# A change to a kernel

A Trainium2 kernel in raw Bass. Each change is traced through the code before it is run; then its result is given, and at the end why.

## The inputs

From the reference program:

~~~python
kernel_name = 'mk_recurrent_d2_jaxref_r8_dc5f8d'
~~~

The reference program's inputs, by name, type and shape:

~~~text
L0_attn_x: float32 [2, 1024, 128]
L0_attn_WQ: float32 [128, 128]
L0_attn_WK: float32 [128, 128]
L0_attn_WV: float32 [128, 128]
L0_attn_WO: float32 [128, 128]
L0_ffn_gate: float32 [128, 8]
L0_ffn_experts_w1: float32 [8, 128, 512]
L0_ffn_experts_w2: float32 [8, 512, 128]
L0_ffn_experts_w3: float32 [8, 128, 512]
L1_attn_W_omega: float32 [128, 128]
L1_attn_b_omega: float32 [128]
L1_attn_log_scale: float32 [128]
L1_attn_ln_gamma: float32 [512]
L1_attn_ln_beta: float32 [512]
L1_attn_W1: float32 [256, 512]
L1_attn_b1: float32 [256]
L1_attn_W2: float32 [128, 256]
L1_attn_b2: float32 [128]
L1_ffn_router_w: float32 [128, 8]
L1_ffn_w0_kernel: float32 [8, 128, 688]
L1_ffn_w1_kernel: float32 [8, 128, 688]
L1_ffn_wo_kernel: float32 [8, 688, 128]
~~~

## The kernel

This version passes the check below. Parts that the changes do not touch are left out, as marked.

~~~python
from contextlib import ExitStack
import numpy as np
import concourse.bass as bass
from concourse import mybir
ALU = mybir.AluOpType
ACT = mybir.ActivationFunctionType
F32 = mybir.dt.float32
BF16 = mybir.dt.bfloat16
I32 = mybir.dt.int32
I16 = mybir.dt.int16
AX_X = mybir.AxisListType.X
P = 128
B, S, D = 2, 1024, 128
T = B * S
NT = T // P
H, DK = 16, 8
HG = 4
NG = B * (H // HG)
QT = S // P
E = 8
# ... lines 21 to 26 left out
G1, C1 = 8, 64
# ... lines 28 to 38 left out
SCALE = float(DK) ** -0.5
C_ID, C_UP, C_LT, C_SEL, C_K128, C_BLK, C_SLOT, C_DUMP = 0, 128, 256, 384, 392, 408, 448, 576
C_GRP = 608
C_W = 624
# ... lines 43 to 58 left out
    half, kt = STAGES[stage]
# ... lines 60 to 64 left out
        for half in range(2 if i >= QT // 2 else 1):
# ... lines 66 to 74 left out
POSITION_STEPS = 22
SPREAD_BANK = (1, 3, 0, 2)
SCATTER_AT, SCATTER_EVERY = 3 * EXP_UNITS + 20, 3
# ... lines 78 to 84 stand in the diff
    steps, due = [], []
    def count(step):
        steps.append(step)
# ... lines 88 to 92 left out
        for half in range(2):
# ... lines 94 to 110 left out
def all_plans():
    stream = maxima_stream()
    place = [0, 0]
    def maxima(upto):
        part = []
# ... lines 116 to 164 left out
def build(nc, x, WQ, WK, WV, WO, gate, w1, w2, w3, WomT, b_om, log_scale, gamma, beta, W1T, b1, W2T, b2,
# ... lines 166 to 174 left out
    with ExitStack() as ctx:
        def sb(name, shape, dt=F32):
            return ctx.enter_context(nc.sbuf_tensor(name, shape, dt))
        def sem(name):
            return ctx.enter_context(nc.semaphore(name))
        C = sb("C", [P, C_W])
        ident = C[:, C_ID:C_ID + P]
        bc = sb("bc", [P, 4, P], BF16)
        ident_b, upper_b, before_b, ones_b = (bc[:, i, :] for i in range(4))
        ones_d = sb("ones_d", [P, P])
# ... lines 185 to 187 left out
        xn = rows[0][:, :, 0:D]
# ... lines 189 to 194 left out
        rt = sb("rt", [P, 11, NT, E])
        rs = sb("rs", [P, 8, NT])
        sel_b = sb("sel_b", [P, 2, NT, E], BF16)
        cmp = sb("cmp", [P, NB0 * E])
# ... lines 199 to 202 left out
        AW, MW = 101 * 256, 66 * 256
        arena = sb("arena", [P, AW + MW])
        def region(at, words, dt=F32):
            a = arena[:, at:at + words]
            return a if dt is F32 else a.bitcast(dt)
# ... lines 208 to 225 left out
        A2 = AW
# ... lines 227 to 243 left out
        pscale = region(A2 + 2048, 1024)
        rpos = region(A2 + 3072, 1024)
        yb1 = region(A2, 4 * 512).rearrange("p (s m d) -> p s m d", s=4, m=4)
        WomT_sb = region(12288, 128)
        W1g = region(12416, 1024).rearrange("p (c o) -> p c o", c=4)
# ... lines 249 to 252 left out
              [region(13824 + s * 2144 + 2 * H1, HT * D).rearrange("p (k d) -> p k d", k=HT)] for s in range(2)]
        hT1 = region(18112, 2 * HT * 512).rearrange("p (s k c) -> p s k c", s=2, k=HT)
# ... lines 255 to 261 stand in the diff
        vecs = sb("vecs", [P, 16])
        ctxT = region(0, 8192).rearrange("p (c t) -> p c t", c=4)
        tmpA = region(8192, 2048)
        tmpB = region(10240, 2048)
        cosT = region(A2 + 8192, 2048)
        sinT = region(A2 + 10240, 2048)
        h1g = region(8192, 4096).rearrange("p (o t) -> p o t", o=2)
        banks = ctx.enter_context(nc.psum_tensor("banks", [P, 8, 512], F32))
        psE = banks[:, 0:4, :].rearrange("p (s a) c -> p s (a c)", s=2)
        psM = banks[:, 4:6, :]
        psO = banks[:, 6:8, :].rearrange("p a c -> p (a c)")
# ... lines 273 to 275 left out
        turned_in, mixed = banks[:, 4, 0:P], banks[:, 5, 0:D]
        names = """sum_ps sum_sb ld_const bc_done rows_in half_ready sqrt0_in sqrt0_out ld_spread stacked_done sel_ps sel_a sel_d ld_proj ld_moe0 ld_posr ld_L1 pads_in pads1_in xn_ready xT_ps xT_sb proj_ps
            p1_done rem_done v_ps v_sb ld_gate lg_ps lg_sb selb_ready pre_ps pre_sb routed
            m_ready m_free e_ready e_free pv_done o_evac turned mp_ready mrow_ready
            aT_ps aT_sb s_ps rows_ready scattered blkpos_ready a_ps a_sb g_ps u_ps
            sg_done hid_done w1_now w3_now y_ps y_done f_done gated ew_free om_ps om_done
# ... lines 282 to 288 stand in the diff
        qk_store = [sem(f"qk_store{i}") for i in range(B)]
        slot_in = [sem(f"slot_in{i}") for i in range(3)]
# ... lines 291 to 298 left out
        def chain(eng, name):
            count = [0]
            def link(ins):
                count[0] += 1
# ... lines 303 to 312 stand in the diff
                sp.dma_start(x_in[:, QT * b:QT * b + QT, :], x_t[:, QT * b:QT * b + QT, :]).then_inc(ld_x[b], 16)
            sp.dma_start(C[:, :], consts).then_inc(Z["ld_const"], 16)
# ... lines 315 to 321 left out
            for s in range(3):
                for rows_at, o, value in ((slice(KR, P), 0, 0), (slice(KR, TALL), 1, 0), (slice(TALL, P), 1, 2)):
                    sp.dma_start(fill[rows_at, s, :, o, :],
                                 bass.AP(spread_rows.tensor, (3 * HG * DK + value) * 2 * HG * KR,
                                         [[0, rows_at.stop - rows_at.start], [0, HG], [1, S]])).then_inc(Z["rows_in"], 16)
            sp.wait_ge(Z["gate_zero"], 1)
# ... lines 328 to 349 left out
            def load_block(c, j):
                sp.dma_start(xb0[:, c, :], xs0[bass.ds(j * P, P), :]).then_inc(xb_in[c], 16)
# ... lines 352 to 366 left out
            def load_results():
# ... lines 368 to 370 left out
                for c in range(2):
                    tiles = slice(8 * c, 8 * c + 8)
                    sp.dma_start(ya[:, tiles, :], ys[0][c * S:(c + 1) * S, :].rearrange("(n p) d -> p n d", p=P)).then_inc(ld_y[c], 16)
                    sp.dma_start(yb[:, tiles, :], ys[0][T + c * S:T + (c + 1) * S, :].rearrange("(n p) d -> p n d", p=P)).then_inc(ld_y[c], 16)
                sp.dma_start(x1, x_t).then_inc(Z["ld_posr"], 16)
            for g in range(NG):
                if g == EXPERTS_AT[0] + 1:
                    sp.dma_start(vecs[:, 0:1], b_om.rearrange("(p o) -> p o", o=1)).then_inc(Z["ld_vecs"], 16)
                    sp.dma_start(vecs[:, 1:2], log_scale.rearrange("(p o) -> p o", o=1)).then_inc(Z["ld_vecs"], 16)
# ... lines 380 to 385 stand in the diff
                    sp.wait_ge(Z["rows_in"], 16 * 9)
                for half in range(2):
# ... lines 388 to 403 left out
                                 w2.rearrange("e (k p) h -> p e k h", p=P)).then_inc(Z["ld_moe0"], 16)
                elif g == 4:
# ... lines 406 to 418 stand in the diff
                s = e % 2
                if e >= 2:
                    sp.wait_ge(Z["g1_ps"], HT * (e - 1))
# ... lines 422 to 430 left out
            for e in range(E):
                load_expert(e)
                if e == 3:
                    sp.wait_ge(Z["scattered"], 16 * 4 * NT)
                    sp.dma_start(dest, dest1[0:SLOTS1, :].rearrange("(p j) o -> p (j o)", p=P)).then_inc(Z["dest_in"], 16)
            for s in range(4):
                sp.wait_ge(y1_out[s], 64 * (E // 4))
            for c in range(2):
                tiles = slice(8 * c, 8 * c + 8)
                sp.dma_start(ya[:, tiles, :], ys[1][c * S:(c + 1) * S, :].rearrange("(n p) d -> p n d", p=P)).then_inc(ld_y1[c], 16)
                sp.dma_start(yb[:, tiles, :], ys[1][T + c * S:T + (c + 1) * S, :].rearrange("(n p) d -> p n d", p=P)).then_inc(ld_y1[c], 16)
            for i, (t0, t1) in enumerate(((0, 4), (4, 8), (8, 12), (12, 14), (14, 16))):
                sp.wait_ge(Z["x2_done"], i + 1)
                sp.dma_start(out_t[:, t0:t1, :], x1[:, t0:t1, :]).then_inc(Z["out_done"], 16)
            sp.wait_ge(Z["out_done"], 16 * 5)
        @block.gpsimd
        def _(pool):
# ... lines 448 to 495 left out
        def _(act):
# ... lines 497 to 512 left out
            for c in range(4):
                cols = slice(512 * c, 512 * c + 512)
                for v in (2 * c, 2 * c + 1):
                    part = (parts_q, parts_k)[v % 2]
# ... lines 517 to 520 left out
                for v in (2 * c, 2 * c + 1):
                    part = (parts_q, parts_k)[v % 2]
# ... lines 523 to 537 left out
            def x_copy(c, j):
# ... lines 539 to 541 left out
                act.copy(xT0[:, c % 2, :], turned_in).then_inc(Z["a_sb"], 1)
# ... lines 543 to 548 left out
            def gather_w3(c, j):
# ... lines 550 to 553 left out
                act.copy(w_now[:, c % 2, 1, :], w3_sb[:, bass.ds(e * 512, 512)]).then_inc(Z["w3_now"], 1)
            def experts0():
                act.wait_ge(Z["ld_moe0"], 48)
                act.wait_ge(Z["blkpos_ready"], 1)
# ... lines 558 to 563 left out
                with act.Fori(0, (NB0 - 3) // 2) as i:
                    for c in range(2):
                        gather_w3(c + 1, 2 * i + c + 3)
# ... lines 567 to 572 stand in the diff
            act.wait_ge(qk_store[0], 64)
            act.wait_ge(qk_store[1], 64)
            e = 0
            for k in range(NG + 1):
                for step in PLANS[k]:
                    if step[0] == "exp":
                        _, stage, heads = step
# ... lines 580 to 584 left out
                        act.activation(Pr[:, r % 4, heads[0]:heads[-1] + 1, 0:n],
                                       ring_e[e % 3][:, 0:len(heads) * n].rearrange("p (j c) -> p j c", j=len(heads)), ACT.Exp,
                                       scale=SCALE).then_inc(Z["e_free"], 1)
                        e += 1
                    elif step[0] == "counts":
                        act.wait_ge(Z["gates_d"], 1)
                        act.activation(rs[:, 3, :], rs[:, 2, :], ACT.Exp).then_inc(Z["gates_exp"], 1)
                    elif step[0] == "evac":
                        _, g, half = step
                        act.wait_ge(Z["pv_done"], NS * g + (NS if half else QT // 2))
                        if g >= 1:
                            act.wait_ge(Z["turned"], 2 * (g - 1) + half + 1)
                        act.copy(OT[:, 512 * half:512 * half + 512], O).then_inc(Z["o_evac"], 1)
                    elif step[0] == "experts0":
# ... lines 599 to 604 stand in the diff
            for c in range(2, 4):
# ... lines 606 to 619 stand in the diff
                    act.wait_ge(Z["hid1_done"], HT * e + k - 1)
                act.activation(act1[HP[k], k % 2, :], psE[0:HS[k][1], k % 2, 0:512],
                               ACT.Gelu_apprx_tanh).then_inc(Z["act1_done"], 1)
            for e in range(E):
                for k in range(HT):
                    gelu1(e, k)
                    if (e, k) == (2, 1):
                        act.wait_ge(Z["phi_ready"], 1)
                        act.activation(sinT, tmpB, ACT.Sin).then_inc(Z["sin_done"], 1)
                        act.activation(tmpA, tmpB, ACT.Abs).then_inc(Z["abs_ready"], 1)
                    elif (e, k) == (3, 1):
                        act.wait_ge(Z["abs_ready"], 1)
                        act.activation(cosT, tmpA, ACT.Sin, bias=vecs[:, 13:14], scale=-1.0).then_inc(Z["trig_done"], 1)
# ... lines 633 to 638 left out
                    elif (e, k) == (6, 5):
                        act.wait_ge(Z["sum_in"], 2)
                        act.activation(tmpB, ctxT[:, 3, :], ACT.Square).then_inc(Z["sq_done"], 1)
                    elif (e, k) == (7, 1):
                        act.wait_ge(Z["sum_ps"], 1)
                        act.copy(sums[:, 0, :], psO[:, 0:512]).then_inc(Z["sum_sb"], 1)
            act.wait_ge(Z["sum_ps"], 2)
            act.copy(sums[:, 1, :], psO[:, 512:1024]).then_inc(Z["sum_sb"], 1)
# ... lines 647 to 659 left out
        def _(dve):
# ... lines 661 to 673 left out
            def norm_rows(b):
# ... lines 675 to 679 left out
                for n in range(QT * b, QT * b + QT):
                    ins = dve.tensor_scalar(xn[:, n, :], x1[:, n, :], mv[:, n, 0:1], rstd[:, 2, n:n + 1],
                                            ALU.subtract, ALU.mult)
                    if n % 4 == 3:
                        ins.then_inc(Z["xn1_ready"], 1)
# ... lines 685 to 697 left out
            def refine(tiles):
                var, sq, inv, t = (rstd[:, i, tiles] for i in range(4))
                link(dve.reciprocal(inv, sq))
                link(dve.tensor_tensor(t, inv, inv, ALU.mult))
                link(dve.tensor_tensor(t, t, var, ALU.mult))
                link(dve.tensor_scalar(t, t, -0.5, 1.5, ALU.mult, ALU.add))
                link(dve.tensor_tensor(inv, inv, t, ALU.mult))
# ... lines 705 to 711 stand in the diff
                link(dve.tensor_tensor(t, onehot, values, ALU.mult))
                link(dve.tensor_reduce(dst, t, AX_X, ALU.add))
            R = [rt[:, i, :, :] for i in range(11)]
            r_ = [rs[:, i, :] for i in range(8)]
            tileS = [C[:, C_DUMP:C_DUMP + NT], C[:, C_DUMP + NT:C_DUMP + 2 * NT]]
            dve.memset(gate_sb[:, :, :], 0.0).then_inc(Z["gate_zero"], 1)
# ... lines 718 to 750 left out
            for c in range(4):
                cols = slice(512 * c, 512 * c + 512)
                for v in (2 * c, 2 * c + 1):
                    part = (parts_q, parts_k)[v % 2]
# ... lines 755 to 760 left out
                for v in (2 * c, 2 * c + 1):
                    part = (parts_q, parts_k)[v % 2]
# ... lines 763 to 803 left out
                yield dve.tensor_tensor(sel_b[:, 0, :, :], R[2], R[3], ALU.add).then_inc(Z["selb_ready"], 1)
                yield dve.tensor_tensor(r_[2], r_[1], r_[0], ALU.subtract).then_inc(Z["gates_d"], 1)
# ... lines 806 to 850 left out
                yield dve.tensor_scalar(blk_e[:, :], blk_f[:, 3, :], float(E - 1), None, ALU.min).then_inc(Z["blkpos_ready"], 1)
# ... lines 852 to 872 left out
            def experts0():
                dve.wait_ge(Z["ld_moe0"], 48)
                dve.wait_ge(Z["e_ready"], EXP_UNITS * EXPERTS_AT[0])
                dve.wait_ge(Z["blkpos_ready"], 1)
# ... lines 877 to 894 left out
            def combine(sem_, value, c):
                tiles = slice(8 * c, 8 * c + 8)
                dve.wait_ge(sem_, value)
                dve.tensor_tensor(ya[:, tiles, :], ya[:, tiles, :], yb[:, tiles, :], ALU.add).then_inc(Z["f_done"], 1)
            def finish(layer, c):
                tiles = slice(4 * c, 4 * c + 4)
# ... lines 901 to 906 stand in the diff
            def unit_ready():
                dve.wait_ge(Z["m_ready"], unit + 1)
                return ring_m[unit % 4]
            for k in range(-1, NG + 1):
                for step in PLANS[k]:
                    if step[0] == "p1":
                        _, g, heads, i, half = step
                        n = min(512, (i + 1) * P - 512 * half)
                        ps = unit_ready()
                        part = mpart[:, :, :].rearrange("p (j i) h -> p j i h", j=HG)[:, heads[0]:heads[-1] + 1, i, half]
# ... lines 917 to 923 left out
                        ins.then_inc(Z["m_free"], 1)
                        unit += 1
                    elif step[0] == "logits":
                        c = step[1]
                        ps = unit_ready()
                        dve.tensor_copy(rt[:, 0, 4 * c:4 * c + 4, :], ps[:, 0:4 * E].rearrange("p (n e) -> p n e", e=E)).then_inc(Z["lg_sb"], 1)
                        dve.wait_ge(Z["lg_sb"], c + 1)
                        dve.sem_inc(Z["m_free"], 1)
# ... lines 932 to 939 left out
                        dve.tensor_copy(R[6], ps[:, 256:384].rearrange("p (n e) -> p n e", e=E)).then_inc(Z["pre_sb"], 1)
                        dve.wait_ge(Z["pre_sb"], 1)
                        dve.sem_inc(Z["m_free"], 1)
                        unit += 1
                    elif step[0] == "negmax":
                        _, g, half = step
# ... lines 946 to 954 left out
                    elif step[0] == "maxrow":
                        _, g, half = step
# ... lines 957 to 961 left out
                        dve.sem_inc(Z["m_free"], 1)
                        unit += 1
                    elif step[0] == "turn":
                        _, g, half = step
# ... lines 966 to 978 left out
                    elif step[0] == "attn_turn":
                        c = step[1]
                        dve.tensor_copy(attnT0[:, 512 * c:512 * c + 512], unit_ready()).then_inc(Z["aT0_sb"], 1)
                        dve.wait_ge(Z["aT0_sb"], c + 1)
                        dve.sem_inc(Z["m_free"], 1)
                        unit += 1
                    elif step[0] == "attn_out":
                        c = step[1]
                        dve.tensor_copy(s_sb[:, 4 * c:4 * c + 4, :], unit_ready().rearrange("p (n d) -> p n d", d=D)).then_inc(Z["m_free"], 1)
                        unit += 1
                    elif step[0] == "finish":
                        if step[1] == 0:
                            dve.wait_ge(Z["m_free"], unit)
# ... lines 992 to 995 left out
                    elif step[0] == "x_turn":
                        c = step[1]
                        dve.tensor_copy(xnT[:, 512 * c:512 * c + 512], unit_ready()).then_inc(Z["xT0_sb"], 1)
                        dve.wait_ge(Z["xT0_sb"], c + 1)
                        dve.sem_inc(Z["m_free"], 1)
                        unit += 1
# ... lines 1002 to 1007 stand in the diff
                dve.wait_ge(Z["gated"], 2)
                dve.wait_ge(Z["s_ps"], c - 1)
                link(dve.tensor_tensor(ya[:, tiles, :], ya[:, tiles, :], psM[:, c % 2, :].rearrange("p (n d) -> p n d", d=D), ALU.mult))
                link(dve.tensor_tensor(x1[:, tiles, :], x1[:, tiles, :], ya[:, tiles, :], ALU.add))
            norm_moments(1)
            norm_rows(1)
# ... lines 1014 to 1048 stand in the diff
            dve.wait_ge(Z["om_ps"], 4)
            for c in range(4):
                dve.scalar_tensor_tensor(tmpA[:, 512 * c:512 * c + 512], psE[:, c // 2, 512 * (c % 2):512 * (c % 2) + 512], vecs[:, 0:1],
                                         pscale[:, 512 * (c % 2):512 * (c % 2) + 512], ALU.add,
                                         ALU.mult).then_inc(Z["om_done"], 1)
            dve.wait_ge(Z["cb_ps"], 1)
            link(dve.tensor_tensor(vecs[:, 14:16], psO[:, 0:2], vecs[:, 10:12], ALU.add))
# ... lines 1056 to 1072 stand in the diff
                link(dve.scalar_tensor_tensor(r_[2 + a], r_[4], 1.0 / 16.0, r_[2 + a], ALU.mult, ALU.add))
                link(dve.tensor_tensor(r_[2 + a], r_[2 + a], tileS[a], ALU.subtract))
# ... lines 1075 to 1080 stand in the diff
            def averaged(t):
                tv = t.rearrange("p (b t) -> p b t", b=B)
                link(dve.tensor_tensor(tv, tv, rpos.unsqueeze(1).to_broadcast([P, B, S]), ALU.mult))
            def phase_half(b):
                cols = slice(S * b, S * b + S)
                dve.wait_ge(Z["om_done"], 4)
                link(dve.tensor_tensor_scan(tmpB[:, cols], ones_f[:, 0:1].to_broadcast([P, S]), tmpA[:, cols], 0.0, ALU.mult, ALU.add))
            def phase_less(w):
                link(dve.scalar_tensor_tensor(tmpB, tmpA, -w, tmpB, ALU.mult, ALU.add))
            def first_layer_centred():
                dve.wait_ge(Z["wg_ps"], 1)
                for c in range(4):
# ... lines 1093 to 1099 stand in the diff
                elif (e, k) == (0, 5):
                    link(dve.tensor_scalar(tmpA, tmpB, 1.0 / TWO_PI, ROUND, ALU.mult, ALU.add))
                    link(dve.tensor_scalar(tmpA, tmpA, ROUND, None, ALU.subtract))
# ... lines 1103 to 1110 left out
                elif (e, k) == (2, 3):
                    dve.wait_ge(Z["sin_done"], 1)
# ... lines 1113 to 1142 left out
                    dve.tensor_tensor(cosT, cosT, ctxT[:, 3, :], ALU.add).then_inc(Z["sum_in"], 1)
                elif (e, k) == (6, 4):
                    dve.wait_ge(Z["sq_done"], 2)
                    dve.tensor_tensor(tmpA, tmpA, tmpB, ALU.add).then_inc(Z["sum_in"], 1)
# ... lines 1147 to 1150 left out
                    dve.tensor_tensor(tmpA, tmpA, tmpB, ALU.add).then_inc(Z["sum_in"], 1)
# ... lines 1152 to 1178 left out
                dve.tensor_copy(yb1[:, e % 4, :, :], psM[:, e % 2, :].rearrange("p (m d) -> p m d", m=4)).then_inc(Z["y1_done"], 1)
# ... lines 1180 to 1231 left out
        def _(pe):
# ... lines 1233 to 1244 left out
            for c in range(4):
# ... lines 1246 to 1255 left out
                for n in range(4):
                    ins = pe.matmul(psM[:, 1, P * n:P * n + P], xnT[:, 512 * c + P * n:512 * c + P * n + P], wqkv[:, 2, :],
                                    start=True, stop=True)
                ins.then_inc(Z["v_ps"], 1)
            def counts(l, n, ps):
                pe.wait_ge(Z["selb_ready"], l + 1)
# ... lines 1262 to 1278 stand in the diff
                w, half, j = u // 2 % 2, u % 2, u // 4
                if 2 <= u < 4:
# ... lines 1281 to 1283 left out
                pe.matmul(banks[0:KR, SPREAD_BANK[u % 4], :], spread_w[0:3 * HG * DK, w, j, :],
# ... lines 1285 to 1341 left out
            unit = 0
            e = 0
            loaded = -1
            def unit_free():
                if unit >= 4:
                    pe.wait_ge(Z["m_free"], unit - 3)
                return ring_m[unit % 4]
            pe.wait_ge(Z["rows_in"], 16 * 9)
            for k in range(-1, NG + 1):
                for step in PLANS[k]:
                    if step[0] == "exp":
                        _, stage, heads = step
# ... lines 1354 to 1367 left out
                    elif step[0] == "p1":
                        _, g, heads, i, half = step
# ... lines 1370 to 1395 left out
                        pe.sem_inc(Z["m_ready"], 1)
                        unit += 1
                    elif step[0] == "maxrow":
                        _, g, half = step
# ... lines 1400 to 1407 left out
                    elif step[0] == "pv":
                        _, g, stage = step
# ... lines 1410 to 1421 left out
                    elif step[0] == "turn":
                        _, g, half = step
# ... lines 1424 to 1430 left out
                        pe.sem_inc(Z["m_ready"], 1)
                        unit += 1
                    elif step[0] == "experts0":
                        pe.wait_ge(Z["e_free"], e)
                        pe.wait_ge(Z["m_free"], unit)
                        experts0()
                        pe.wait_ge(Z["y_done"], NB0)
                    elif step[0] == "attn_turn":
# ... lines 1439 to 1441 left out
                        ins.then_inc(Z["m_ready"], 1)
                        unit += 1
                    elif step[0] == "attn_out":
                        c = step[1]
                        ps = unit_free()
                        pe.wait_ge(Z["aT0_sb"], c + 1)
# ... lines 1448 to 1450 left out
                        ins.then_inc(Z["m_ready"], 1)
                        unit += 1
                    elif step[0] == "x_turn":
                        ps = unit_free()
                        pe.wait_ge(Z["xn1_ready"], step[1] + 1)
                        for n in range(4):
# ... lines 1457 to 1462 stand in the diff
                        for n in range(QT):
                            ins = pe.matmul(ps[:, E * n:E * n + E], xnT[:, P * n:P * n + P], gate_sb[:, 1, 0:E], start=True, stop=True)
                        ins.then_inc(Z["m_ready"], 1)
                        unit += 1
            pe.wait_ge(Z["m_free"], unit)
            for c in range(2, 4):
                for n in range(4):
                    ins = pe.transpose(psM[:, c % 2, P * n:P * n + P], attn[:, 4 * c + n, :], ident)
                ins.then_inc(Z["aT_ps"], 1)
            for c in range(2, 4):
                pe.wait_ge(Z["aT_sb"], 2)
                for n in range(4):
# ... lines 1475 to 1514 stand in the diff
                if k == 0:
                    pe.wait_ge(w_in[s], 48 * uses)
                if e == 0 and k == 0:
                    pe.wait_ge(Z["disp_sb"], G1)
                if not isinstance(e, int) or HT * e + k >= 2:
                    pe.wait_ge(Z["act1_done"], HT * e + k - 1)
                if k == 1 and e:
                    pe.wait_ge(Z["hid1_done"], HT * e)
                if k == HT - 1:
                    pe.matmul(psE[:, k % 2, 0:512], up_tail[s], XT1[:, e, :, :], start=True, stop=True).then_inc(Z["g1_ps"], 1)
                    return
                pe.matmul(psE[0:hn, k % 2, 0:512], ew[s][0][:, h0:h0 + hn], XT1[:, e, :, :], start=True, stop=True).then_inc(Z["g1_ps"], 1)
                if not isinstance(e, int) or HT * e + k >= 2:
                    pe.wait_ge(Z["hid1_done"], HT * e + k - 1)
                pe.matmul(psE[0:hn, k % 2, 512:1024], ew[s][1][:, TW + h0:TW + h0 + hn], XT1[:, e, :, :], start=True, stop=True).then_inc(Z["u1_ps"], 1)
            def down1(s, e):
                pe.wait_ge(wo_in[s], 48 * (e // 2 + 1))
                pe.wait_ge(Z["hid1_done"], HT * (e + 1))
                if e >= 2:
                    pe.wait_ge(Z["y1_done"], e - 1)
                if e == 0:
                    pe.wait_ge(Z["tail_zero"], 1)
# ... lines 1537 to 1541 left out
            def moments(a, src):
                pe.wait_ge(Z["sum_in"], 2 * a + 1)
                for c in range(4):
                    ins = pe.matmul(psO[32 * c:32 * c + 32, 512 * a:512 * a + 512], ones_d[:, 0:32], src[:, 512 * c:512 * c + 512],
                                    start=True, stop=True)
                ins.then_inc(Z["sum_ps"], 1)
            for e in range(E):
                for k in range(HT):
# ... lines 1550 to 1555 stand in the diff
            moments(1, tmpA)
            down1(1, E - 1)
            for a in range(2):
# ... lines 1559 to 1656 left out
~~~

## The check

Each version is built for the chip and then run in the instruction-level simulator with its race detector on. The run must end, and the outputs must be finite and agree with the reference within bounds. A version can fail by a data race, a semaphore race, a deadlock, NaN or inf, wrong values, a read of memory that it has not written, or a refusal by the build. The simulator fills memory that was never written with NaN and refuses most reads of bytes that still belong to an earlier tile.

## Change 1, to the kernel above

~~~diff
--- before.py
+++ after.py
@@ -78,7 +78,7 @@
 EXPERTS_AT = (6, 3)
 MIDDLE = {2: [("attn_turn", 0)], 4: [("attn_turn", 1)], 7: [("attn_out", 0)], 9: [("attn_out", 1)],
           16: [("combine", 0)], 19: [("combine", 1)], 21: [("gate", 0), ("gate", 1)], 25: [("finish", 0)], 26: [("finish", 1)],
-          28: [("norm", 0)], 30: [("norm", 1)], 39: [("x_turn", 0)], 41: [("x_turn", 1)], 45: [("logits1",), ("scale",)]}
+          28: [("norm", 0)], 30: [("norm", 1)], 39: [("x_turn", 0)], 41: [("x_turn", 1)], 45: [("logits1",)], 46: [("route_max",)], 49: [("route_exp",), ("scale",)], 50: [("route_choice",)], 56: [("places1",)], 57: [("route_places",)]}
 MAX_TILES = ((3, 0, 2, 1), (7, 4, 6, 5))
 OPENING, LEAD, ROW_DELAY = 22, 40, 3
 def maxima_stream():
@@ -255,7 +255,8 @@
         act1 = region(24256, 1024).rearrange("p (s c) -> p s c", s=2)
         XT1 = region(A2 + 12288, E * 512).rearrange("p (e g c) -> p e g c", e=E, g=G1)
         oh = region(18112, 8 * 512).rearrange("p (n c) -> p n c", n=8)
-        iota = region(25280, 512)
+        oh0 = region(A2 + 8192, 8 * 512).rearrange("p (n c) -> p n c", n=8)
+        iota = cmp[:, 0:C1]
         dest = region(25792, E * 4, I32)
         assert 25792 + E * 4 <= AW
         sums = shared[:, 0:1024].rearrange("p (a t) -> p a t", a=2)
@@ -282,7 +283,7 @@
             phi_ready abs_ready trig_done ctx_ready sq_done st_ps wprep cb_ps rb_diag rb_ps
             rb_sb h1_ps h1_pre h1_act h2_ps s1_done out_done dve_chain route_op gates_exp gates_d v_ones
             r_done p2_done mem_set zero_o x2_done wg_ps wg_done el_done sqrt_in sqrt_out
-            y1_done disp_ps disp_sb oh_ready dest_in sin_done u1_ps g1_ps hid1_done act1_done gate_zero tail_zero xn1_ready sum_in aT0_sb xT0_sb ld_vecs"""
+            y1_done disp_ps disp_sb oh_ready dest_in sin_done u1_ps g1_ps hid1_done act1_done gate_zero tail_zero xn1_ready sum_in aT0_sb xT0_sb ld_vecs ld_iota"""
         Z = {n: sem(n) for n in names.split()}
         mrow_in = [sem(f"mrow_in{i}") for i in range(2)]
         ld_x = [sem(f"ld_x{i}") for i in range(2)]
@@ -303,10 +304,10 @@
                 ins.then_inc(Z[name], 1)
                 eng.wait_ge(Z[name], count[0])
             return link
-        def over_tiles(a):
-            return a.unsqueeze(1).to_broadcast([P, NT, E])
+        def over_tiles(a, n=NT):
+            return a.unsqueeze(1).to_broadcast([P, n, E])
         def over_experts(a):
-            return a.unsqueeze(2).to_broadcast([P, NT, E])
+            return a.unsqueeze(2).to_broadcast([P, a.shape[1], E])
         @block.sync
         def _(sp):
             for b in range(B):
@@ -380,6 +381,8 @@
                     sp.dma_start(vecs[:, 2:6], gamma.rearrange("(c p) -> p c", p=P), allow_slow_non_contiguous=True).then_inc(Z["ld_vecs"], 16)
                     sp.dma_start(vecs[:, 6:10], beta.rearrange("(c p) -> p c", p=P), allow_slow_non_contiguous=True).then_inc(Z["ld_vecs"], 16)
                     sp.dma_start(vecs[:, 10:12], b1.rearrange("(c p) -> p c", p=P), allow_slow_non_contiguous=True).then_inc(Z["ld_vecs"], 16)
+                    sp.wait_ge(Z["blkpos_ready"], 1)
+                    sp.dma_start(iota, bass.AP(pos_rows.tensor, 2 * S, [[0, P], [1, C1]])).then_inc(Z["ld_iota"], 16)
                     first_blocks()
                     later_blocks()
                 if g == 0:
@@ -406,13 +409,12 @@
                     sp.dma_start(dest1[0:SLOTS1, :].rearrange("(p j) o -> p (j o)", p=P), ids[:, 2 * NT:4 * NT]).then_inc(Z["pads1_in"], 16)
                 elif g == 5:
                     sp.dma_start(ys[1][0:2 * T, :], pad_rows[0:2 * T, 0:D]).then_inc(Z["pads1_in"], 16)
+            sp.wait_ge(Z["f_done"], 2)
+            sp.dma_start(pscale, bass.AP(pos_rows.tensor, 0, [[0, P], [1, S]])).then_inc(Z["ld_L1"], 16)
+            sp.dma_start(rpos, bass.AP(pos_rows.tensor, S, [[0, P], [1, S]])).then_inc(Z["ld_L1"], 16)
             sp.wait_ge(Z["pv_done"], NG * NS)
             sp.dma_start(WomT_sb, WomT).then_inc(Z["ld_L1"], 16)
             sp.dma_start(W1g, W1T.rearrange("(c p) o -> p c o", p=P)).then_inc(Z["ld_L1"], 16)
-            sp.wait_ge(Z["f_done"], 2)
-            sp.dma_start(pscale, bass.AP(pos_rows.tensor, 0, [[0, P], [1, S]])).then_inc(Z["ld_L1"], 16)
-            sp.dma_start(rpos, bass.AP(pos_rows.tensor, S, [[0, P], [1, S]])).then_inc(Z["ld_L1"], 16)
-            sp.dma_start(iota, bass.AP(pos_rows.tensor, 2 * S, [[0, P], [1, 512]])).then_inc(Z["ld_L1"], 16)
             sp.dma_start(W2T_sb, W2T.rearrange("(c p) o -> p c o", p=P)).then_inc(Z["ld_L1"], 16)
             sp.dma_start(b2_sb, bass.AP(b2.tensor, 0, [[0, P], [1, D]])).then_inc(Z["ld_L1"], 16)
             def load_expert(e):
@@ -567,6 +569,14 @@
                         silu(c, 2 * i + c + 2)
                         x_copy(c + 1, 2 * i + c + 3)
                 silu(0, NB0 - 1)
+            def route_exp(b):
+                half = rt[:, 1, QT * b:QT * b + QT, :]
+                act.wait_ge(Z["gates_d"], 2 + b)
+                act.activation(half, half, ACT.Exp).then_inc(Z["gates_exp"], 1)
+            def dispatched(g):
+                act.wait_ge(Z["disp_ps"], g + 1)
+                ps = banks[:, g, :] if g < G1 // 2 else psM[:, g % 2, :]
+                act.copy(XT1[:, :, g, :], ps.rearrange("p (e c) -> p e c", e=E)).then_inc(Z["disp_sb"], 1)
             def gate_half(times, c):
                 act.wait_ge(Z["f_done"], 2 * times + c + 1)
                 act.activation(ya[:, 8 * c:8 * c + 8, :], ya[:, 8 * c:8 * c + 8, :], ACT.Silu).then_inc(Z["gated"], 1)
@@ -599,6 +609,8 @@
                         experts0()
                     elif step[0] == "gate":
                         gate_half(0, step[1])
+                    elif step[0] == "route_exp":
+                        route_exp(0)
                     elif step[0] == "scale":
                         act.wait_ge(Z["ld_vecs"], 16 * 5)
                         act.activation(vecs[:, 12:13], vecs[:, 1:2], ACT.Exp).then_inc(Z["el_done"], 1)
@@ -606,14 +618,15 @@
                 act.wait_ge(Z["aT_ps"], c - 1)
                 act.copy(attnT[:, 512 * c:512 * c + 512], psM[:, c % 2, :]).then_inc(Z["aT_sb"], 1)
             sqrt_of(1)
+            for g in range(3):
+                dispatched(g)
             for c in range(2, 4):
                 act.wait_ge(Z["xT_ps"], 3 + c)
                 act.copy(xnT[:, 512 * c:512 * c + 512], psM[:, c % 2, :]).then_inc(Z["xT_sb"], 1)
-            act.wait_ge(Z["gates_d"], 2)
-            act.activation(rt[:, 1, :, :], rt[:, 1, :, :], ACT.Exp).then_inc(Z["gates_exp"], 1)
-            for g in range(G1):
-                act.wait_ge(Z["disp_ps"], g + 1)
-                act.copy(XT1[:, :, g, :], psM[:, g % 2, :].rearrange("p (e c) -> p e c", e=E)).then_inc(Z["disp_sb"], 1)
+            route_exp(1)
+            dispatched(3)
+            for g in range(G1 // 2, G1):
+                dispatched(g)
             def gelu1(e, k):
                 act.wait_ge(Z["g1_ps"], HT * e + k + 1)
                 if not isinstance(e, int) or HT * e + k >= 2:
@@ -705,7 +718,7 @@
             def first_max(values, best, onehot, t1, t2):
                 link(dve.tensor_reduce(best, values, AX_X, ALU.max))
                 link(dve.tensor_tensor(t1, values, over_experts(best), ALU.is_equal))
-                link(dve.tensor_tensor(t1, t1, over_tiles(C[:, C_SEL:C_SEL + E]), ALU.mult))
+                link(dve.tensor_tensor(t1, t1, over_tiles(C[:, C_SEL:C_SEL + E], values.shape[1]), ALU.mult))
                 link(dve.tensor_reduce(t2, t1, AX_X, ALU.max))
                 link(dve.tensor_tensor(onehot, t1, over_experts(t2), ALU.is_equal))
             def picked(dst, onehot, values, t):
@@ -901,6 +914,40 @@
                 dve.wait_ge(Z["gated"], 2 * layer + c // 2 + 1)
                 link(dve.tensor_tensor(ya[:, tiles, :], ya[:, tiles, :], s_sb[:, tiles, :], ALU.mult))
                 return dve.tensor_tensor(x1[:, tiles, :], x1[:, tiles, :], ya[:, tiles, :], ALU.add)
+            chosen = [sel_b[:, 0, :, :], sel_b[:, 1, :, :]]
+            def halves(b):
+                tiles = slice(QT * b, QT * b + QT)
+                return [t[:, tiles, :] for t in R], [t[:, tiles] for t in r_], [t[:, tiles, :] for t in chosen]
+            def route_max(b):
+                R, r_, _ = halves(b)
+                link(dve.tensor_reduce(r_[0], R[0], AX_X, ALU.max))
+                dve.tensor_tensor(R[1], R[0], over_experts(r_[0]), ALU.subtract).then_inc(Z["gates_d"], 1)
+            def route_choice(b):
+                R, r_, chosen = halves(b)
+                dve.wait_ge(Z["gates_exp"], 2 + b)
+                link(dve.tensor_reduce(r_[0], R[1], AX_X, ALU.add))
+                link(dve.reciprocal(r_[1], r_[0]))
+                link(dve.tensor_tensor(R[0], R[1], over_experts(r_[1]), ALU.mult))
+                first_max(R[0], r_[0], chosen[0], R[4], r_[4])
+                link(dve.scalar_tensor_tensor(R[1], chosen[0], 0.0, R[0], ALU.is_equal, ALU.mult))
+                first_max(R[1], r_[1], chosen[1], R[4], r_[4])
+                dve.sem_inc(Z["selb_ready"], 1)
+                link(dve.scalar_tensor_tensor(R[3], chosen[0], 0.0, chosen[1], ALU.is_equal, ALU.mult))
+            def route_places(b, ps, read):
+                R, _, chosen = halves(b)
+                first, second, total = (ps[:, 64 * i:64 * i + 64].rearrange("p (n e) -> p n e", e=E) for i in range(3))
+                dve.wait_ge(Z["pre_ps"], 2 + b)
+                link(dve.tensor_scalar(R[7], total, float(C1), None, ALU.min))
+                dve.scalar_tensor_tensor(R[4], first, 1.0, chosen[0], ALU.add, ALU.mult)
+                dve.tensor_copy(R[5], first)
+                link(dve.tensor_tensor(R[6], second, R[7], ALU.add))
+                dve.sem_inc(read, 1)
+                link(dve.scalar_tensor_tensor(R[10], R[6], 1.0, R[3], ALU.add, ALU.mult))
+                link(dve.tensor_tensor(R[4], R[4], R[10], ALU.add))
+            def one_hot(g, dst):
+                dve.tensor_tensor(dst.rearrange("p i (e c) -> p i e c", e=E),
+                                  iota.unsqueeze(1).unsqueeze(1).to_broadcast([P, 2, E, C1]),
+                                  R[4][:, 2 * g:2 * g + 2, :].unsqueeze(3).to_broadcast([P, 2, E, C1]), ALU.is_equal).then_inc(Z["oh_ready"], 1)
             choice, positions = choice0(), positions0()
             unit = 0
             dve.wait_ge(Z["mem_set"], 2)
@@ -1002,6 +1049,17 @@
                     elif step[0] == "logits1":
                         dve.tensor_copy(R[0][:, 0:QT, :], unit_ready()[:, 0:QT * E].rearrange("p (n e) -> p n e", e=E)).then_inc(Z["m_free"], 1)
                         unit += 1
+                    elif step[0] == "route_max":
+                        dve.wait_ge(Z["m_free"], unit)
+                        route_max(0)
+                    elif step[0] == "route_choice":
+                        route_choice(0)
+                    elif step[0] == "route_places":
+                        route_places(0, unit_ready(), Z["m_free"])
+                        unit += 1
+                        dve.wait_ge(Z["ld_iota"], 16)
+                        for g in range(G1 // 2):
+                            one_hot(g, oh0[:, 2 * g:2 * g + 2, :])
             assert next(choice, None) is None and next(positions, None) is None
             for c in range(2, 4):
                 tiles = slice(4 * c, 4 * c + 4)
@@ -1014,35 +1072,12 @@
             dve.wait_ge(Z["lg_ps"], 1)
             dve.tensor_copy(R[0][:, QT:NT, :], psE[:, 0, 0:QT * E].rearrange("p (n e) -> p n e", e=E)).then_inc(Z["lg_sb"], 1)
             dve.wait_ge(Z["lg_sb"], 5)
-            link(dve.tensor_reduce(r_[0], R[0], AX_X, ALU.max))
-            dve.tensor_tensor(R[1], R[0], over_experts(r_[0]), ALU.subtract).then_inc(Z["gates_d"], 1)
-            dve.wait_ge(Z["gates_exp"], 2)
-            link(dve.tensor_reduce(r_[0], R[1], AX_X, ALU.add))
-            link(dve.reciprocal(r_[1], r_[0]))
-            link(dve.tensor_tensor(R[0], R[1], over_experts(r_[1]), ALU.mult))
-            chosen = [sel_b[:, 0, :, :], sel_b[:, 1, :, :]]
-            first_max(R[0], r_[0], chosen[0], R[4], r_[4])
-            link(dve.scalar_tensor_tensor(R[1], chosen[0], 0.0, R[0], ALU.is_equal, ALU.mult))
-            first_max(R[1], r_[1], chosen[1], R[4], r_[4])
-            dve.sem_inc(Z["selb_ready"], 1)
-            link(dve.scalar_tensor_tensor(R[3], chosen[0], 0.0, chosen[1], ALU.is_equal, ALU.mult))
-            dve.wait_ge(Z["pre_ps"], 2)
-            pre = [psM[:, 1, 128 * a:128 * a + 128].rearrange("p (n e) -> p n e", e=E) for a in range(2)]
-            total = psM[:, 1, 256:384].rearrange("p (n e) -> p n e", e=E)
-            link(dve.tensor_scalar(R[7], total, float(C1), None, ALU.min))
-            dve.scalar_tensor_tensor(R[4], pre[0], 1.0, chosen[0], ALU.add, ALU.mult)
-            link(dve.tensor_tensor(R[6], pre[1], R[7], ALU.add))
-            link(dve.scalar_tensor_tensor(R[10], R[6], 1.0, R[3], ALU.add, ALU.mult))
-            link(dve.tensor_tensor(R[4], R[4], R[10], ALU.add))
-            dve.wait_ge(Z["ld_L1"], 16 * 7)
-            for n in range(0, NT, 2):
-                if n >= 8:
-                    dve.wait_ge(Z["disp_ps"], n // 2 - 3)
-                dve.tensor_tensor(oh[:, n % 8:n % 8 + 2, :].rearrange("p i (e c) -> p i e c", e=E),
-                                  iota[:, 0:C1].unsqueeze(1).unsqueeze(1).to_broadcast([P, 2, E, C1]),
-                                  R[4][:, n:n + 2, :].unsqueeze(3).to_broadcast([P, 2, E, C1]), ALU.is_equal).then_inc(Z["oh_ready"], 1)
-                if n == 0:
-                    dve.tensor_copy(R[5], pre[0]).then_inc(Z["pre_sb"], 1)
+            route_max(1)
+            route_choice(1)
+            route_places(1, psM[:, 1, :], Z["pre_sb"])
+            for g in range(G1 // 2, G1):
+                one_hot(g, oh[:, 2 * g - 8:2 * g - 6, :])
+            dve.wait_ge(Z["ld_L1"], 16 * 6)
             dve.wait_ge(Z["el_done"], 1)
             dve.memset(vecs[:, 13:14], HALF_PI)
             link(dve.tensor_scalar(pscale, pscale, vecs[:, 12:13], None, ALU.mult))
@@ -1056,17 +1091,15 @@
             for c in range(4):
                 ins = dve.tensor_scalar(W1g[:, c, :], W1g[:, c, :], vecs[:, 2 + c:3 + c], None, ALU.mult)
             ins.then_inc(Z["wprep"], 1)
-            dve.wait_ge(Z["oh_ready"], G1)
             slots = C[:, C_SLOT:C_SLOT + NT * E].rearrange("p (n e) -> p n e", e=E)
-            dve.wait_ge(Z["pre_sb"], 2)
-            for a in range(2):
+            def slot_of(a):
                 picked(r_[2 + a], chosen[a], R[5 + a], R[4])
                 link(dve.tensor_tensor(R[10], R[5 + a], slots, ALU.add))
                 picked(r_[6 + a], chosen[a], R[10], R[4])
                 link(dve.tensor_scalar(r_[5], r_[2 + a], float(C1), None, ALU.is_lt))
                 link(dve.tensor_tensor(r_[6 + a], r_[6 + a], r_[5], ALU.mult))
                 link(dve.tensor_tensor(rows[a][:, :, W_META], r_[a], r_[5], ALU.mult))
-            for a in range(2):
+            def destination(a):
                 link(dve.tensor_tensor(r_[4], r_[6 + a], r_[2 + a], ALU.subtract))
                 link(dve.tensor_scalar(r_[5], r_[6 + a], 0.0, None, ALU.is_gt))
                 link(dve.scalar_tensor_tensor(r_[2 + a], r_[2 + a], 32.0, C[:, C_GRP:C_GRP + NT], ALU.mult, ALU.add))
@@ -1075,6 +1108,8 @@
                 link(dve.tensor_tensor(r_[2 + a], r_[2 + a], r_[5], ALU.mult))
                 link(dve.tensor_tensor(r_[2 + a], r_[2 + a], tileS[a], ALU.add))
                 dve.tensor_copy(posn[:, a, :], r_[2 + a]).then_inc(Z["routed"], 1)
+            dve.wait_ge(Z["oh_ready"], G1)
+            dve.wait_ge(Z["pre_sb"], 2)
             def summed_half(c, t, b):
                 cols = slice(S * b, S * b + S)
                 link(dve.tensor_tensor_scan(t[:, cols], ones_f[:, 0:1].to_broadcast([P, S]), ctxT[:, c, cols], 0.0, ALU.mult, ALU.add))
@@ -1093,7 +1128,14 @@
                     ins = dve.tensor_tensor(W1g[:, c, :], W1g[:, c, :], psO[:, 512:768], ALU.subtract)
                 ins.then_inc(Z["wg_done"], 1)
             def recurrence(e, k):
-                if (e, k) == (0, 1):
+                if (e, k) == (0, 0):
+                    slot_of(0)
+                elif (e, k) == (1, 0):
+                    destination(0)
+                elif (e, k) == (2, 1):
+                    slot_of(1)
+                    destination(1)
+                elif (e, k) == (0, 1):
                     phase_half(0)
                 elif (e, k) == (0, 3):
                     phase_half(1)
@@ -1262,17 +1304,26 @@
                 chosen = sel_b[:, 0:n // 128, :, :].rearrange("p a n e -> p (a n e)")
                 pe.matmul(ps[:, 0:n], before_b, chosen, start=True, stop=True)
                 pe.matmul(ps[:, 256:256 + n], ones_b, chosen, start=True, stop=True).then_inc(Z["pre_ps"], 1)
-            def places1(ps):
-                pe.wait_ge(Z["selb_ready"], 2)
-                halves = sel_b.rearrange("p a (g i) e -> p i (a g) e", i=2)
-                first = sel_b[:, 0, :, :].rearrange("p (g i) e -> p i g e", i=2)
-                odd = ps[:, 0:256].rearrange("p (m i e) -> p i m e", i=2, e=E)[:, 1, :, :]
-                total = ps[:, 256:384].rearrange("p (g i e) -> p i g e", i=2, e=E)
-                pe.matmul(ps[:, 0:256], before_b, sel_b.rearrange("p a n e -> p (a n e)"), start=True, stop=False)
-                pe.matmul(odd, ones_b, halves[:, 0, :, :], start=False, stop=True)
-                pe.matmul(ps[:, 256:384], ones_b, sel_b[:, 0, :, :].rearrange("p n e -> p (n e)"), start=True, stop=False)
-                pe.matmul(total[:, 0, :, :], ones_b, first[:, 1, :, :], start=False, stop=False)
-                pe.matmul(total[:, 1, :, :], ones_b, first[:, 0, :, :], start=False, stop=True).then_inc(Z["pre_ps"], 1)
+            def places1(b, ps):
+                pe.wait_ge(Z["selb_ready"], 2 + b)
+                tiles = sel_b[:, :, QT * b:QT * b + QT, :]
+                odd = ps[:, 0:128].rearrange("p (a g i e) -> p a i g e", a=2, i=2, e=E)
+                total = ps[:, 128:192].rearrange("p (g i e) -> p i g e", i=2, e=E)
+                part = tiles.rearrange("p a (g i) e -> p a i g e", i=2)
+                pe.matmul(ps[:, 0:128].rearrange("p (a m) -> p a m", a=2), before_b, tiles.rearrange("p a n e -> p a (n e)"),
+                          start=True, stop=False)
+                for a in range(2):
+                    pe.matmul(odd[:, a, 1, :, :], ones_b, part[:, a, 0, :, :], start=False, stop=a == 1)
+                pe.matmul(ps[:, 128:192], ones_b, tiles[:, 0, :, :].rearrange("p n e -> p (n e)"), start=True, stop=False)
+                for i in range(2):
+                    ins = pe.matmul(total[:, i, :, :], ones_b, part[:, 0, 1 - i, :, :], start=False, stop=i == 1)
+                ins.then_inc(Z["pre_ps"], 1)
+            def dispatch(g):
+                pe.wait_ge(Z["oh_ready"], g + 1)
+                ps, source = (banks[:, g, :], oh0) if g < G1 // 2 else (psM[:, g % 2, :], oh)
+                for i in range(2):
+                    ins = pe.matmul(ps, xn[:, 2 * g + i, :], source[:, (2 * g + i) % 8, :], start=(i == 0), stop=(i == 1))
+                ins.then_inc(Z["disp_ps"], 1)
             pe.wait_ge(Z["ld_spread"], 16)
             pe.wait_ge(Z["stacked_done"], 1)
             for u in range(4 * HG):
@@ -1457,6 +1508,12 @@
                             ins = across(4 * step[1] + n, ps[:, P * n:P * n + P])
                         ins.then_inc(Z["m_ready"], 1)
                         unit += 1
+                    elif step[0] == "places1":
+                        ps = unit_free()
+                        places1(0, ps)
+                        pe.wait_ge(Z["pre_ps"], 2)
+                        pe.sem_inc(Z["m_ready"], 1)
+                        unit += 1
                     elif step[0] == "logits1":
                         ps = unit_free()
                         pe.wait_ge(Z["xT0_sb"], 2)
@@ -1475,40 +1532,39 @@
                     q = P * (4 * c + n)
                     ins = pe.matmul(psM[:, c % 2, P * n:P * n + P], attnT[:, q:q + P], wo_sb, start=True, stop=True)
                 ins.then_inc(Z["s_ps"], 1)
+            for g in range(3):
+                dispatch(g)
             for c in range(2, 4):
                 pe.wait_ge(Z["xn1_ready"], c + 1)
                 for n in range(4):
                     ins = across(4 * c + n, psM[:, c % 2, P * n:P * n + P])
                 ins.then_inc(Z["xT_ps"], 1)
+            pe.wait_ge(Z["disp_sb"], 3)
             for n in range(QT, NT):
                 if n % 4 == 0:
                     pe.wait_ge(Z["xT_sb"], 3 + n // 4)
                 ins = pe.matmul(psE[:, 0, E * (n - QT):E * (n - QT) + E], xnT[:, P * n:P * n + P], gate_sb[:, 1, 0:E], start=True, stop=True)
             ins.then_inc(Z["lg_ps"], 1)
-            pe.wait_ge(Z["ld_L1"], 16 * 7)
-            for c in (1, 2, 3, 0):
+            dispatch(3)
+            pe.wait_ge(Z["ld_L1"], 16 * 6)
+            for c in (1, 2, 0, 3):
                 if c == 0:
                     pe.wait_ge(Z["lg_sb"], 5)
+                elif c == 3:
+                    pe.wait_ge(Z["disp_sb"], 4)
                 pe.matmul(psE[:, c // 2, 512 * (c % 2):512 * (c % 2) + 512], WomT_sb, xnT[:, 512 * c:512 * c + 512],
                           start=True, stop=True).then_inc(Z["om_ps"], 1)
-            places1(psM[:, 1, :])
+            places1(1, psM[:, 1, :])
             for o in range(2):
                 for c in range(4):
                     ins = pe.matmul(psO[:, o:o + 1], W1g[:, c, P * o:P * o + P], vecs[:, 6 + c:7 + c], start=(c == 0), stop=(c == 3))
             ins.then_inc(Z["cb_ps"], 1)
-            for g in range(G1):
-                pe.wait_ge(Z["oh_ready"], g + 1)
-                if g == 1:
+            for g in range(G1 // 2, G1):
+                if g == 5:
                     pe.wait_ge(Z["pre_sb"], 2)
-                if g >= 2:
+                elif g >= 6:
                     pe.wait_ge(Z["disp_sb"], g - 1)
-                for i in range(2):
-                    ins = pe.matmul(psM[:, g % 2, :], xn[:, 2 * g + i, :], oh[:, (2 * g + i) % 8, :], start=(i == 0), stop=(i == 1))
-                ins.then_inc(Z["disp_ps"], 1)
-            pe.wait_ge(Z["wprep"], 1)
-            for c in range(4):
-                ins = pe.matmul(psO[:, 512:768], ones_d[:, :], W1g[:, c, :], start=(c == 0), stop=(c == 3))
-            ins.then_inc(Z["wg_ps"], 1)
+                dispatch(g)
             pe.wait_ge(Z["om_done"], 4)
             def up1(s, e, k, uses):
                 h0, hn = HS[k]
@@ -1550,6 +1606,11 @@
                     up1(e % 2, e, k, e // 2 + 1)
                     if k == 1 and e:
                         down1((e - 1) % 2, e - 1)
+                    if (e, k) == (1, 1):
+                        pe.wait_ge(Z["wprep"], 1)
+                        for c in range(4):
+                            ins = pe.matmul(psO[:, 512:768], ones_d[:, :], W1g[:, c, :], start=(c == 0), stop=(c == 3))
+                        ins.then_inc(Z["wg_ps"], 1)
                 if e == E - 2:
                     pe.wait_ge(Z["wg_done"], 1)
                     moments(0, cosT)
~~~

### Trace

1. Hunks in order.
- MIDDLE: adds route_max at 46, route_exp at 49 (with scale), route_choice at 50, places1 at 56 and route_places at 57.
- Regions: `oh0` at A2+8192, 4096 words; `iota` becomes `cmp[:, 0:C1]`.
- Names: `ld_iota`. Helpers: `over_tiles` takes a tile count, and `over_experts` reads it from its operand's shape.
- SP: iota load after `blkpos_ready`; pscale and rpos loads move before the `pv_done` wait; ld_L1 drops from 7 loads to 6.
- ACT: `route_exp`, `dispatched`, new tail order.
- DVE: routing by halves, `one_hot`, two halves of `oh`, slot and destination work moved into `recurrence`.
- PE: `places1(b, ps)`, `dispatch(g)`, tail order, wg matmuls moved to (1,1).

2. Is `iota` legal in `cmp`? cmp is `[P, NB0 * E]` in F32, and the constant block C_BLK..C_SLOT is 40 wide, so 64 columns should fit. The DMA waits for `blkpos_ready` 1, which sits on the write of `blk_e` from `blk_f`, downstream of the compares. Readers: DVE does `dve.wait_ge(Z["ld_iota"], 16)` before the first one_hot. One DMA, 16, one wait. Lines 852 to 872 are left out, so a later use of cmp cannot be seen.

3. ld_L1: pscale, rpos, WomT, W1g, W2T, b2 make 6. Both printed waits read 16*6. A full sum means all have landed, so the changed order is harmless. ld_vecs stays at 5 loads.

4. pscale and rpos (A2+2048..4096) now load after `f_done` 2 only. Does something live there until pv_done? f_done 2 means yb was read by both combines. ya is still read in the tail by the c=2,3 gating, after old pscale could land, so ya is not there. s_sb's place is in left-out lines and cannot be checked. The printed lines show no overlap.

5. Semaphore values, half 0. gates_d is 1 from layer 0; route_max(0) makes 2; ACT `route_exp(0)` waits 2+0. gates_exp goes 1 to 2 and route_choice(0) waits 2. selb_ready goes 1 to 2 and places1(0) waits 2. pre_ps goes 1 to 2; PE waits 2, then increments m_ready; DVE waits m_ready and pre_ps 2. Half 1: gates_d 3, gates_exp 3, selb_ready 3, pre_ps 3, each waited as 2+b = 3. The values agree.

6. Can the ring unit of places1 slip? PE counts its unit at 56 and DVE at 57. A "turn" or "maxrow" unit between them would pair the wrong banks. The placing code, lines 116 to 164, is left out. With 56 and 57 adjacent, only a unit step inserted at that boundary would break it. This stays an open risk, not a finding.

7. Is R[0] complete when route_max reads it? The logits1 copy carries m_free, and `dve.wait_ge(Z["m_free"], unit)` precedes route_max(0). ACT rewrites R[1] tiles 0..7 only after gates_d, and DVE rereads after gates_exp. Closed.

8. places1(0): ps[:,0:128] viewed as (a, 64); start=True clears the bank's bits and sets 128 columns. odd[a,1] adds ones times part[a,0], so tile 1 of each pair gets tile 0's counts. Then start=True on 128:192 clears the bits of 0:128, but nothing more accumulates there. total[i] adds part[0,1-i]: both tiles get the pair sum. This fits the PSUM page of the Trainium skill: clearing takes bits, not data. Shapes [P,4,8] match on both sides. DVE reads 0:64, 64:128, 128:192, matching.

9. route_places frees the bank: R[4] and R[5] reads are unlinked, then `link` on R[6], then sem_inc. Does the increment cover the first two? Vector is a strict FIFO, so finishing R[6] puts the earlier two behind it. Only one PSUM input enters each instruction (R[7] is SBUF). R[4] is reread after two links. Sound.

10. one_hot: g=0..3 writes oh0 slots 0-1..6-7; g=4 writes oh slots 0,1; g=7 writes 6,7. PE reads `source[:, (2 * g + i) % 8, :]`: g=4 gives 0,1; g=7 gives 6,7. No slot is reused, so the removed disp_ps waits are not needed. oh spans 18112..22208 and shares hT1's start; DVE's hT1 writes follow g1_ps, issued after all dispatches. oh0 overlaps sinT/cosT, first written at (2,1) after ACT finished all copies. What occupied A2+8192 before step 57 is in left-out lines.

11. PE tail banks. dispatch(0..2) use banks 0, 1, 2. PE already passed m_free for all units and aT_sb 2, which ACT posts after its last exp, so psE is free. xT goes to banks 4, 5 after xn1_ready 3, 4, which DVE posts after reading s_ps. `pe.wait_ge(Z["disp_sb"], 3)` frees 0..2 before the logits in bank 0. dispatch(3) takes bank 3. om order 1, 2, 0, 3: banks 1 and 2 free; bank 0 after lg_sb 5; bank 3 after disp_sb 4. places1(1) uses bank 5, drained at xT_sb 6. g=4 bank 4, drained at xT_sb 5; g=5 waits pre_sb 2; g=6 waits disp_sb 5; g=7 waits 6. No two engines share a bank.

12. Cycle check. ACT: sqrt_of(1) needs norm_moments(1), which needs s_ps, already sent. Then dispatched 0..2, xT copies, route_exp(1) on gates_d 3 (DVE after lg_ps), dispatched(3). PE waits disp_sb 4 before om 3; ACT reaches it after route_exp(1), which needs only lg_ps. DVE waits pre_ps 3 after that. No cycle.

13. XT1 is written earlier, by dispatched(0..2). attnT and attn reads by PE precede disp_ps in its order; DVE's ya and x1 updates precede norm_moments(1). No printed tenant collides.

14. wg_ps at (1,1): PE emits it after down1(0,0), which needs hid1_done HT. If first_layer_centred ran before (0,5), DVE would wait on PE and PE on DVE. Its call sits in left-out lines; the printed (0,1), (0,3) and opening of (0,5) do not call it. Bank 7 has no other user in the tail till then. W1g scaling is guarded by wprep.

15. Moved slots: does `elif (e, k) == (1, 0)` or `(2, 1)` shadow an older branch? The visible ones are (0,1), (0,3), (0,5), (2,3). ACT at (2,1) needs phi_ready, which must come from an earlier DVE slot; lines 1103 to 1110 are not printed. r_[2..7], R[5], R[6] survive between slots, as slot_of(0)/destination(0) write r_[2], r_[6], and a=1 uses r_[3], r_[7]. `slot_of` uses R[4] as scratch only after oh_ready G1.

16. Scatter: routed reaches 3 at (2,1). SP waits scattered after load_expert(3), whose own first wait is g1_ps 2*HT. Expert 2 is already loaded, so DVE reaches (2,1). No deadlock.

17. Weighing: nothing printed fails. Hidden risks are tenants of A2+8192, the 56/57 unit pairing and the branch slots. The riskiest new access is PE's writes into banks 0..3 by dispatch, closed by aT_sb 2, `disp_sb` 3 and `disp_sb` 4. The forecast is a pass.

Verdict before the run: it passes the check (chance of passing: 76 in 100).

### Result

The version passed the check.

## Why change 1 passed

A near version failed with a data race:

~~~text
RaceCondition: Single-core race (core 0)
READ(rt) without proper synchronization with prior op WRITE(rt) which is DVE instruction #911, but this READ is only synchronized with DVE instructions through #910.
Prior Instruction I-3887 : DVE TensorCopy wait:S[m_ready]>=346 out=[dt.float32@rt_set:[[1408, 128], [1, 64]]] in=[dt.float32@banks_set+2048:[[4096, 128], [1, 64]]]  update:S[m_free]++1
Current Instruction I-3888 : DVE TensorReduce out=[dt.float32@rs_set:[[128, 128], [1, 8]]] in=[dt.float32@rt_set:[[1408, 128], [8, 8], [1, 8]]] op=AluOpType.max axis=AxisListType.X  update:S[dve_chain]++1
~~~

From that version to this one:

~~~diff
--- before.py
+++ after.py
@@ -79,5 +79,5 @@
 MIDDLE = {2: [("attn_turn", 0)], 4: [("attn_turn", 1)], 7: [("attn_out", 0)], 9: [("attn_out", 1)],
           16: [("combine", 0)], 19: [("combine", 1)], 21: [("gate", 0), ("gate", 1)], 25: [("finish", 0)], 26: [("finish", 1)],
-          28: [("norm", 0)], 30: [("norm", 1)], 39: [("x_turn", 0)], 41: [("x_turn", 1)], 45: [("logits1",)], 46: [("route_max",)], 49: [("route_exp",), ("scale",)], 56: [("places1",)], 57: [("route_places",)]}
+          28: [("norm", 0)], 30: [("norm", 1)], 39: [("x_turn", 0)], 41: [("x_turn", 1)], 45: [("logits1",)], 46: [("route_max",)], 49: [("route_exp",), ("scale",)], 50: [("route_choice",)], 56: [("places1",)], 57: [("route_places",)]}
 MAX_TILES = ((3, 0, 2, 1), (7, 4, 6, 5))
 OPENING, LEAD, ROW_DELAY = 22, 40, 3
@@ -1051,5 +1051,7 @@
                         unit += 1
                     elif step[0] == "route_max":
+                        dve.wait_ge(Z["m_free"], unit)
                         route_max(0)
+                    elif step[0] == "route_choice":
                         route_choice(0)
                     elif step[0] == "route_places":
~~~

The easiest break is moving layer 1 half-0 routing into the attention plan. `logits1` copies PSUM logits into `R[0]` and signals only `m_free`. The next routing instruction on DVE is the max reduce of those same tiles. `dve.wait_ge(Z["m_free"], unit)` before `route_max(0)` holds it until that copy has completed, since `unit` already counts it.

The near version lacks this wait. Its message names the pair: I-3887, a TensorCopy into `rt` that updates `m_free`, then I-3888, a TensorReduce of `rt` synchronized only through #910, while the copy is #911. The message thus treats queue order alone as insufficient. The Vector page of the Trainium skill agrees: the DRAIN does not make a same-engine read-after-write safe.

The near version also ran `route_choice(0)` directly after `route_max(0)`. Giving it step 50, after `route_exp` at 49, is a separate change that the race message does not concern. The old tail was protected by `dve.wait_ge(Z["lg_sb"], 5)`, which still guards half 1.

In the tail, `disp_sb` 3 and 4 protect the dispatch banks before PE reuses them, `dispatch(3)` takes bank 3, and `pre_sb` 2 releases bank 5.

The trace in hindsight. Two details of step 15 are false, without effect on the verdict. The branch at (6, 4) is printed too, beside the four it lists. `r_[4]` and `r_[5]` do not survive between slots: `slot_of` writes `r_[5]` and `destination` writes both, as scratch set anew before each use. Step 7 decided the case: it quoted the `m_free` wait whose absence the near version's message reports. Step 11 recounts correctly for banks 0 to 5.

Several steps rest on unseen lines or a guess: step 2 (width and later use of `cmp`), step 4 (the tenant of the pscale region), step 6 (pairing of the steps at 56 and 57), step 10 (earlier tenant of `oh0`), step 14 (where `first_layer_centred` is called), step 15 (other branches) and step 16 (`routed` reaching 3 needs layer 0's count). In step 14, PE needs `hid1_done` of `HT`, all of expert 0, before the wg matmuls. The pass settles these doubts for the check only, not for a chip.

To carry over. When a Vector step is moved to directly follow the copy that fills its input, check that it waits on the semaphore that copy increments, at the value that includes it. Queue order on Vector does not cover the read.
